# Mixture stage: expert weights loaded once per run of tiles that share an expert, with new routing tables and the bias and norm rows moved to the GpSimd queue

A Trainium2 kernel in raw Bass, reviewed for correctness before it was run.

## The reference

~~~python
import numpy as np
import jax
import jax.numpy as jnp
def _softmax(x, axis=-1):
    return jax.nn.softmax(x, axis=axis)
def _gelu(x):
    return jax.nn.gelu(x, approximate=True)
def _silu(x):
    return jax.nn.silu(x)
def _sigmoid(x):
    return jax.nn.sigmoid(x)
def _layernorm(x, axis=-1, eps=1e-05):
    m = jnp.mean(x, axis=axis, keepdims=True)
    v = jnp.var(x, axis=axis, keepdims=True)
    return (x - m) / jnp.sqrt(v + eps)
def _scatter_add(tgt, idx, src, axis=0):
    return tgt.at[idx].add(src)
def _segment_sum(src, seg, n):
    return jax.ops.segment_sum(src, seg, n)
kernel_name = 'mk_gnn_ffn_d1_gnn_r32_b03417'
def setup_inputs(seed: int=0):
    np.random.seed(seed)
    _w = jnp.asarray
    def _rec_inputs():
        import jax
        import jax.numpy as jnp
        _gk = jax.random.key(seed)
        x = -0.000364 + 1 * jax.random.normal(jax.random.fold_in(_gk, 1), (625, 768), jnp.float32)
        src = jax.random.randint(jax.random.fold_in(_gk, 2), (20000,), 0, 625, jnp.int32)
        dst = jnp.minimum((625 * jax.random.uniform(jax.random.fold_in(_gk, 3), (20000,)) ** 2.0).astype(jnp.int32), 19999)
        _o = jnp.argsort(dst, stable=True)
        src = src[_o]
        dst = dst[_o]
        return (x, src, dst)
    x, src, dst = _rec_inputs()
    def _L0_gnn_setup():
        import jax, jax.numpy as jnp
        import numpy as np
        N, E, DIM, HEADS = (625, 10000, 768, 8)
        HD = DIM // HEADS
        EPS = 1e-05
        def layer_norm(x, w, b):
            mu = jnp.mean(x, axis=-1, keepdims=True)
            var = jnp.var(x, axis=-1, keepdims=True)
            return (x - mu) * jax.lax.rsqrt(var + EPS) * w + b
        def gatv2(x, src, dst, Ws, bs, Wd, bd, attn):
            H, D = attn.shape
            fs = (x @ Ws + bs).reshape(-1, H, D)
            fd = (x @ Wd + bd).reshape(-1, H, D)
            e = jax.nn.leaky_relu(fs[src] + fd[dst], 0.2)
            logits = jnp.einsum('ehd,hd->eh', e, attn)
            m = jax.ops.segment_max(logits, dst, num_segments=N)
            ex = jnp.exp(logits - m[dst])
            denom = jax.ops.segment_sum(ex, dst, num_segments=N)
            alpha = ex / denom[dst]
            out = jax.ops.segment_sum(alpha[:, :, None] * fs[src], dst, num_segments=N)
            return jax.nn.elu(out)
        key = jax.random.key(seed)
        ks = jax.random.split(key, 10)
        s = 1.0 / np.sqrt(DIM)
        return {'x': jax.random.normal(ks[0], (N, DIM), jnp.float32), 'src': jax.random.randint(ks[1], (E,), 0, N, jnp.int32), 'dst': jax.random.randint(ks[2], (E,), 0, N, jnp.int32), 'W1s': jax.random.normal(ks[3], (DIM, DIM), jnp.float32) * s, 'b1s': jnp.zeros((DIM,), jnp.float32), 'W1d': jax.random.normal(ks[4], (DIM, DIM), jnp.float32) * s, 'b1d': jnp.zeros((DIM,), jnp.float32), 'attn1': jax.random.normal(ks[5], (HEADS, HD), jnp.float32) * s, 'ln1_w': jnp.ones((DIM,), jnp.float32), 'ln1_b': jnp.zeros((DIM,), jnp.float32), 'Wos': jax.random.normal(ks[6], (DIM, DIM), jnp.float32) * s, 'bos': jnp.zeros((DIM,), jnp.float32), 'Wod': jax.random.normal(ks[7], (DIM, DIM), jnp.float32) * s, 'bod': jnp.zeros((DIM,), jnp.float32), 'attno': jax.random.normal(ks[8], (1, DIM), jnp.float32) * s, 'lno_w': jnp.ones((DIM,), jnp.float32), 'lno_b': jnp.zeros((DIM,), jnp.float32)}
    _L0_gnn_all = _L0_gnn_setup()
    _L0_gnn_in = {k: v for k, v in _L0_gnn_all.items() if k in ('W1s', 'b1s', 'W1d', 'b1d', 'attn1', 'ln1_w', 'ln1_b', 'Wos', 'bos', 'Wod', 'bod', 'attno', 'lno_w', 'lno_b')}
    del _L0_gnn_all
    def _L0_ffn_setup():
        import jax, jax.numpy as jnp
        import numpy as np
        SEQ, BATCH, EMBED = (1024, 2, 768)
        E = 16
        FFN_H = 1536
        K_SHARED = 1
        K_ROUTE = 3
        LN_EPS = 1e-05
        NEG_INF = -1000000000.0
        key = jax.random.key(seed)
        ks = jax.random.split(key, 4)
        x = jax.random.normal(ks[0], (SEQ, BATCH, EMBED), dtype=jnp.float32)
        gate_w = jax.random.normal(ks[1], (EMBED, E), dtype=jnp.float32) * 0.02
        gate_b = jnp.zeros((E,), jnp.float32)
        fc1_w = jax.random.normal(ks[2], (E, EMBED, FFN_H), dtype=jnp.float32) * 0.02
        fc1_b = jnp.zeros((E, FFN_H), jnp.float32)
        ln_w = jnp.ones((E, FFN_H), jnp.float32)
        ln_b = jnp.zeros((E, FFN_H), jnp.float32)
        fc2_w = jax.random.normal(ks[3], (E, FFN_H, EMBED), dtype=jnp.float32) * 0.02
        fc2_b = jnp.zeros((E, EMBED), jnp.float32)
        return {'x': x, 'gate_w': gate_w, 'gate_b': gate_b, 'fc1_w': fc1_w, 'fc1_b': fc1_b, 'ln_w': ln_w, 'ln_b': ln_b, 'fc2_w': fc2_w, 'fc2_b': fc2_b}
    _L0_ffn_all = _L0_ffn_setup()
    _L0_ffn_in = {k: v for k, v in _L0_ffn_all.items() if k in ('gate_w', 'gate_b', 'fc1_w', 'fc1_b', 'ln_w', 'ln_b', 'fc2_w', 'fc2_b')}
    del _L0_ffn_all
    return {'x': x, 'src': src, 'dst': dst, 'L0_gnn_W1s': _L0_gnn_in['W1s'], 'L0_gnn_b1s': _L0_gnn_in['b1s'], 'L0_gnn_W1d': _L0_gnn_in['W1d'], 'L0_gnn_b1d': _L0_gnn_in['b1d'], 'L0_gnn_attn1': _L0_gnn_in['attn1'], 'L0_gnn_ln1_w': _L0_gnn_in['ln1_w'], 'L0_gnn_ln1_b': _L0_gnn_in['ln1_b'], 'L0_gnn_Wos': _L0_gnn_in['Wos'], 'L0_gnn_bos': _L0_gnn_in['bos'], 'L0_gnn_Wod': _L0_gnn_in['Wod'], 'L0_gnn_bod': _L0_gnn_in['bod'], 'L0_gnn_attno': _L0_gnn_in['attno'], 'L0_gnn_lno_w': _L0_gnn_in['lno_w'], 'L0_gnn_lno_b': _L0_gnn_in['lno_b'], 'L0_ffn_gate_w': _L0_ffn_in['gate_w'], 'L0_ffn_gate_b': _L0_ffn_in['gate_b'], 'L0_ffn_fc1_w': _L0_ffn_in['fc1_w'], 'L0_ffn_fc1_b': _L0_ffn_in['fc1_b'], 'L0_ffn_ln_w': _L0_ffn_in['ln_w'], 'L0_ffn_ln_b': _L0_ffn_in['ln_b'], 'L0_ffn_fc2_w': _L0_ffn_in['fc2_w'], 'L0_ffn_fc2_b': _L0_ffn_in['fc2_b']}
def reference(x, src, dst, L0_gnn_W1s, L0_gnn_b1s, L0_gnn_W1d, L0_gnn_b1d, L0_gnn_attn1, L0_gnn_ln1_w, L0_gnn_ln1_b, L0_gnn_Wos, L0_gnn_bos, L0_gnn_Wod, L0_gnn_bod, L0_gnn_attno, L0_gnn_lno_w, L0_gnn_lno_b, L0_ffn_gate_w, L0_ffn_gate_b, L0_ffn_fc1_w, L0_ffn_fc1_b, L0_ffn_ln_w, L0_ffn_ln_b, L0_ffn_fc2_w, L0_ffn_fc2_b):
    import jax
    import jax.numpy as jnp
    def _L0_gnn_ref(x, src, dst, W1s, b1s, W1d, b1d, attn1, ln1_w, ln1_b, Wos, bos, Wod, bod, attno, lno_w, lno_b):
        import jax, jax.numpy as jnp
        import numpy as np
        N, E, DIM, HEADS = (625, 10000, 768, 8)
        HD = DIM // HEADS
        EPS = 1e-05
        def layer_norm(x, w, b):
            mu = jnp.mean(x, axis=-1, keepdims=True)
            var = jnp.var(x, axis=-1, keepdims=True)
            return (x - mu) * jax.lax.rsqrt(var + EPS) * w + b
        def gatv2(x, src, dst, Ws, bs, Wd, bd, attn):
            H, D = attn.shape
            fs = (x @ Ws + bs).reshape(-1, H, D)
            fd = (x @ Wd + bd).reshape(-1, H, D)
            e = jax.nn.leaky_relu(fs[src] + fd[dst], 0.2)
            logits = jnp.einsum('ehd,hd->eh', e, attn)
            m = jax.ops.segment_max(logits, dst, num_segments=N)
            ex = jnp.exp(logits - m[dst])
            denom = jax.ops.segment_sum(ex, dst, num_segments=N)
            alpha = ex / denom[dst]
            out = jax.ops.segment_sum(alpha[:, :, None] * fs[src], dst, num_segments=N)
            return jax.nn.elu(out)
        h = gatv2(x, src, dst, W1s, b1s, W1d, b1d, attn1).reshape(N, DIM)
        h = layer_norm(h + x, ln1_w, ln1_b)
        out = gatv2(h, src, dst, Wos, bos, Wod, bod, attno).reshape(N, DIM)
        return layer_norm(out, lno_w, lno_b)
    def _L0_ffn_ref(x, gate_w, gate_b, fc1_w, fc1_b, ln_w, ln_b, fc2_w, fc2_b):
        import jax, jax.numpy as jnp
        import numpy as np
        SEQ, BATCH, EMBED = (1024, 2, 768)
        E = 16
        FFN_H = 1536
        K_SHARED = 1
        K_ROUTE = 3
        LN_EPS = 1e-05
        NEG_INF = -1000000000.0
        S, B, D = x.shape
        T = S * B
        xf = x.reshape(T, D)
        scores = xf @ gate_w + gate_b
        scores = scores.at[:, :K_SHARED].set(NEG_INF)
        probs = jax.nn.softmax(scores, axis=-1)
        topv, topi = jax.lax.top_k(probs, K_ROUTE)
        combine = jnp.zeros((T, E), xf.dtype)
        combine = combine.at[jnp.arange(T)[:, None], topi].add(topv)
        combine = combine.at[:, :K_SHARED].add(1.0)
        h = jnp.einsum('td,edh->eth', xf, fc1_w) + fc1_b[:, None, :]
        h = jax.nn.gelu(h, approximate=False)
        mu = h.mean(-1, keepdims=True)
        var = h.var(-1, keepdims=True)
        h = (h - mu) * jax.lax.rsqrt(var + LN_EPS) * ln_w[:, None, :] + ln_b[:, None, :]
        y = jnp.einsum('eth,ehd->etd', h, fc2_w) + fc2_b[:, None, :]
        out = jnp.einsum('te,etd->td', combine, y)
        return out.reshape(S, B, D)
    x = x + _L0_gnn_ref(_layernorm(x, axis=-1), src, dst, L0_gnn_W1s, L0_gnn_b1s, L0_gnn_W1d, L0_gnn_b1d, L0_gnn_attn1, L0_gnn_ln1_w, L0_gnn_ln1_b, L0_gnn_Wos, L0_gnn_bos, L0_gnn_Wod, L0_gnn_bod, L0_gnn_attno, L0_gnn_lno_w, L0_gnn_lno_b)
    x = x + _L0_ffn_ref(_layernorm(x, axis=-1)[None], L0_ffn_gate_w, L0_ffn_gate_b, L0_ffn_fc1_w, L0_ffn_fc1_b, L0_ffn_ln_w, L0_ffn_ln_b, L0_ffn_fc2_w, L0_ffn_fc2_b)[0]
    return x
_drawn_inputs = setup_inputs
def setup_inputs(seed=0):
    import zlib
    import numpy as np
    out = dict(_drawn_inputs(seed))
    spreads = {'L0_gnn_b1s': (0.0, 0.1),
     'L0_gnn_b1d': (0.0, 0.8),
     'L0_gnn_ln1_w': (1.0, 0.2),
     'L0_gnn_ln1_b': (0.0, 0.1),
     'L0_gnn_bos': (0.0, 0.1),
     'L0_gnn_bod': (0.0, 0.392),
     'L0_gnn_lno_w': (1.0, 0.2),
     'L0_gnn_lno_b': (0.0, 0.1),
     'L0_ffn_gate_b': (0.0, 0.1),
     'L0_ffn_fc1_b': (0.0, 0.1),
     'L0_ffn_ln_w': (1.0, 0.2),
     'L0_ffn_ln_b': (0.0, 0.1),
     'L0_ffn_fc2_b': (0.0, 0.1)}
    factors = {'L0_gnn_W1d': 3.143}
    for name, (base, spread) in spreads.items():
        noise = np.random.default_rng([zlib.crc32(name.encode()), seed]).standard_normal(out[name].shape)
        drawn = base * np.exp(spread * noise) if base else spread * noise
        out[name] = jnp.asarray(drawn.astype(out[name].dtype))
    for name, factor in factors.items():
        out[name] = (out[name] * factor).astype(out[name].dtype)
    return out
~~~

## The kernel before

This version passed the check below.

Parts that the change does not touch are left out, as marked.

~~~python
import concourse.bass as bass
from concourse import mybir
from contextlib import ExitStack, contextmanager
F32 = mybir.dt.float32
F16 = mybir.dt.float16
I32 = mybir.dt.int32
ALU = mybir.AluOpType
ACT = mybir.ActivationFunctionType
AX = mybir.AxisListType
N, D, E_GNN = 625, 768, 20000
P, T = 125, 5
ET = E_GNN // P
KD = D // 128
HALF = D // 2
SLOPE, EPS = 0.2, 1e-5
ABSENT = -1e30
TRASH = N * N
G = 8
LAG_B, LAG_S = 2, 5
X, FF = 16, 1536
TOP = 3
KF = FF // 128
S = 128
SHARED = (N + S - 1) // S
MAXT = SHARED + (N * TOP + X * (S - 1)) // S
MINT = SHARED + (N * TOP + S - 1) // S
NTAB = MAXT + 1
@contextmanager
def stage(nc):
    used = []
    def sem(name):
        used.append(nc.alloc_semaphore(name))
# ... lines 33 to 44 left out
def gnn_moe(nc, a, out):
    top = ExitStack()
    with top:
        def sb(name, shape, dt=F32, ctx=top):
            return ctx.enter_context(nc.sbuf_tensor(name, shape, dt))
        def dram(name, shape, dt=F32):
            return nc.dram_tensor(name, shape, dt, kind="Internal").ap()
        bank = [top.enter_context(nc.psum_tensor(f"bank{i}", [128, 512], F32)) for i in range(8)]
# ... lines 53 to 74 left out
def graph_layers(nc, a, gnn, sb, dram, bank, x_rows, ident, eps, before, ones, slot_out):
# ... lines 76 to 98 left out
    with stage(nc) as (prep, sem):
# ... lines 100 to 112 left out
        with nc.Block() as block:
# ... lines 114 to 131 left out
            @block.gpsimd
            def _(pool):
                nc.gpsimd.memset(absent[:], ABSENT).then_inc(absent_ok, 1)
                link = Chain(pool, pool_chain)
# ... lines 136 to 146 left out
                nc.gpsimd.iota(src_iota[:], pattern=[[1, N]], base=0, channel_multiplier=0,
                               allow_small_or_imprecise_dtypes=True).then_inc(const_ok, 1)
            @block.scalar
            def _(act):
                act.dma_start(ends[:, 0, :], a["src"].rearrange("(p t) -> p t", p=P)).then_inc(ends_in, 16)
                act.dma_start(ends[:, 1, :], a["dst"].rearrange("(p t) -> p t", p=P)).then_inc(ends_in, 16)
                act.wait_ge(const_ok, 1)
                act.wait_ge(var_ok, 1)
                nc.scalar.activation(std[:], mv[:, :, 1], ACT.Sqrt, bias=eps[0:P, :]).then_inc(prep_act, 1)
            @block.vector
            def _(dve):
# ... lines 158 to 173 left out
                with dve.Fori(0, ET // 8) as g:
                    for b in range(2):
                        dve.wait_ge(keys_turned, 2 * g + b)
                        nc.vector.tensor_copy(key_col[:, b, :], key[:, bass.ds(g * 8 + 4 * b, 4)]).then_inc(cols_ok, 1)
                    for b in range(2):
                        dve.wait_ge(keys_turned, 2 * g + b + 1)
# ... lines 180 to 203 left out
    for k in range(2):
        H = heads[k]
        HD = D // H
        Ws, Wd, bs, bd, attn, ln_w, ln_b = inputs(k)
        with stage(nc) as (project, sem):
# ... lines 209 to 215 left out
            with nc.Block() as block:
# ... lines 217 to 228 left out
                def _(act):
                    for c, v in enumerate((bs, bd, attn, ln_w, ln_b)):
                        flat = v if len(v.shape) == 1 else v.rearrange("h d -> (h d)")
                        act.dma_start(vecs[:, c, :], flat.partition_broadcast(P)).then_inc(vec_in, 16)
                    for n in range(2 * T):
                        act.wait_ge(turned, n + 1)
# ... lines 235 to 262 left out
                def _(dve):
# ... lines 264 to 267 left out
                    for n in range(2 * T):
# ... lines 269 to 284 left out
                        nc.vector.tensor_reduce(table_rows[:, n % 4, D:D + H],
                                                prod[:].rearrange("p (h d) -> p h d", h=H),
                                                AX.X, ALU.add).then_inc(tab_row_ok, 1)
                        dve.wait_ge(tab_row_ok, n + 1)
        with stage(nc) as (edges, sem):
# ... lines 290 to 298 left out
            if k == 0:
                hot = sb("hot", [P, 2, 2, N], F16, edges)
                hot_ok, counted = sem("hot_ok"), sem("counted")
                REST = N - 512
            with nc.Block() as block:
                @block.gpsimd
                def _(pool):
                    def copy_idx(u, n):
                        nc.gpsimd.tensor_copy(idx[:, u, :], edge_idx[:, bass.ds(n, 1), :]
                                              .rearrange("p o c -> p (o c)")).then_inc(idx_ok, 1)
                    def gather_source(u, n, g, again):
                        copy_idx(u, n)
                        pool.wait_ge(idx_ok, n + 1)
                        if again:
                            pool.wait_ge(logit_ok, n + 1 - G)
                        nc.gpsimd.sem_inc(go, 1)
                        nc.gpsimd.indirect_dma_start(
                            z[:, u, :], None, fs_tab[k],
                            bass.IndirectOffsetOnAxis(ap=idx[:, u, 0:1], axis=0)).then_inc(src_in[u], 16)
                    def add_destination(u, g):
                        pool.wait_ge(src_in[u], g * 16 + 16)
                        nc.gpsimd.sem_inc(go, 1)
                        nc.gpsimd.indirect_dma_start(
# ... lines 322 to 324 left out
                    def scatter(u, n):
                        pool.wait_ge(logit_ok, n + 1)
                        pool.wait_ge(scattered, n * 16)
                        nc.gpsimd.sem_inc(go, 1)
                        nc.gpsimd.indirect_dma_start(
                            logit_tab[k], bass.IndirectOffsetOnAxis(ap=idx[:, u, 2:3], axis=0),
                            logit[:, u, :], None).then_inc(scattered, 16)
                    for u in range(G):
                        gather_source(u, u, 0, False)
# ... lines 334 to 347 left out
                    for u in range(LAG_S):
                        scatter(G - LAG_S + u, ET - LAG_S + u)
                    pool.wait_ge(scattered, 16 * ET)
                @block.vector
                def _(dve):
                    def reduce_tile(u, n, g, again):
                        b = u % 2
                        if k == 0:
                            if again or u >= 2:
                                dve.wait_ge(counted, n - 1)
                            for c in range(2):
                                nc.vector.tensor_scalar(hot[:, b, c, :], src_iota[:], end_f[:, c, bass.ds(n, 1)],
                                                        None, ALU.is_equal).then_inc(hot_ok, 1)
                        dve.wait_ge(sum_in[u], g * 16 + 16)
                        if again:
# ... lines 363 to 367 left out
                        else:
                            nc.vector.scalar_tensor_tensor(out=relu[:, b, :], in0=z[:, u, 0:D], scalar=0.0,
                                                           in1=attn_s[:, 1, :], op0=ALU.max,
                                                           op1=ALU.mult).then_inc(relu_ok, 1)
                            dve.wait_ge(relu_ok, n + 1)
                            nc.vector.tensor_reduce(part[:, b, :], relu[:, b, :].rearrange("p (h d) -> p h d", h=H),
                                                    AX.X, ALU.add).then_inc(part_ok, 1)
                        dve.wait_ge(part_ok, n + 1)
                        nc.vector.tensor_tensor(logit[:, u, :], part[:, b, :], z[:, u, D:D + H],
# ... lines 377 to 407 left out
        with stage(nc) as (attend, sem):
            LEAD, RING = min(2, H), 4
            HEADS = T * H
# ... lines 411 to 423 left out
            with nc.Block() as block:
# ... lines 425 to 490 left out
                def _(dve):
                    link = Chain(dve, achain)
                    def maxima(t):
# ... lines 494 to 496 left out
                        nc.vector.tensor_reduce(negmax[:, t % 2, :], pair[:, t % 2].rearrange("p s h -> p h s"),
                                                AX.X, ALU.max, negate=True).then_inc(max_ok, 1)
                    def weigh(n):
                        t, h = divmod(n, H)
# ... lines 501 to 504 left out
                    def finish(t):
# ... lines 506 to 509 left out
                        for c in range(2):
                            hh = max(H // 2, 1)
                            scale = rden[:, (c * hh) % H:(c * hh) % H + hh]
                            nc.vector.tensor_tensor(
                                o[:, c * HALF:(c + 1) * HALF].rearrange("p (h d) -> p h d", h=hh),
                                bank[2 * (t % 2) + c][0:P, 0:HALF].rearrange("p (h d) -> p h d", h=hh),
                                scale.unsqueeze(2).to_broadcast([P, hh, HALF // hh]), ALU.mult).then_inc(mul_ok, 1)
                        dve.wait_ge(mul_ok, 2 * t + 2)
                        nc.vector.tensor_scalar(o_neg[:], o[:], 0.0, None, ALU.min).then_inc(neg_ok, 1)
                        dve.wait_ge(elu_ok, t + 1)
                        link(nc.vector.scalar_tensor_tensor(out=o[:], in0=o[:], scalar=0.0, in1=o_neg[:],
# ... lines 521 to 524 left out
                        else:
                            link(nc.vector.tensor_scalar(res[:, t, :], o[:], -1.0, None, ALU.add))
                        row_stats(nc, link, res[:, t, :], D, stats, mv[:, t, :])
                    maxima(0)
                    for n in range(HEADS):
# ... lines 530 to 532 left out
                        weigh(n)
                        if n >= H and h == min(1, H - 1):
                            finish(t - 1)
                    finish(T - 1)
# ... lines 537 to 540 left out
                    for t in range(T):
                        link(nc.vector.scalar_tensor_tensor(out=res[:, t, :], in0=res[:, t, :], scalar=mv[:, t, 0:1],
                                                            in1=vecs[:, 3, :], op0=ALU.subtract, op1=ALU.mult))
                        link(nc.vector.scalar_tensor_tensor(out=res[:, t, :], in0=res[:, t, :],
                                                            scalar=rstd[:, t:t + 1], in1=vecs[:, 4, :],
                                                            op0=ALU.mult, op1=ALU.add))
                        if k == 1:
                            link(nc.vector.tensor_tensor(x_rows[:, t, :], x_rows[:, t, :], res[:, t, :], ALU.add))
def mixture(nc, a, out, moe, sb, dram, bank, x_rows, ident, eps, before, ones, slot_out):
    def mb(name, shape, dt=F32):
        return sb(name, shape, dt, moe)
    gate_w, gate_b, fc1_w, fc1_b, ln_w, ln_b, fc2_w, fc2_b = (
        a["L0_ffn_" + n] for n in ("gate_w", "gate_b", "fc1_w", "fc1_b", "ln_w", "ln_b", "fc2_w", "fc2_b"))
    token_rows = dram("token_rows", (N, D))
    slot_token = dram("slot_token", (NTAB * S, 1), I32)
    topv = mb("topv", [P, TOP, T])
    slot_i = mb("slot_i", [P, TOP * T], I32)
    tile_expert = mb("tile_expert", [1, NTAB], I32)
    last_tile = mb("last_tile", [1, 1], I32)
    with stage(nc) as (route, sem):
        def rb(name, shape, dt=F32):
            return sb(name, shape, dt, route)
        xf = rb("xf", [P, T, D])
        xfT = rb("xfT", [128, KD, N])
        gw = rb("gw", [128, KD, X])
        gbias = rb("gbias", [P, X])
        mv, stats = rb("r_mv", [P, T, 2]), rb("r_stats", [P, 2, 6])
        std, rstd = rb("r_std", [P, T]), rb("r_rstd", [P, T])
        pr = rb("pr", [P, T, X])
        m = rb("m", [P, T])
        eq = rb("eq", [P, T, X])
        chosen = rb("chosen", [P, TOP, T, X])
        sel = rb("sel", [P, T, X])
        pos = rb("pos", [P, T, X])
        total = rb("total", [P, X])
        tiles = rb("tiles", [P, X])
        more = rb("more", [P, X])
        ends = rb("tile_ends", [P, X])
        one_x = rb("one_x", [P, X])
        iota_x = rb("iota_x", [P, X])
        iota_j = rb("iota_j", [1, NTAB])
        at_or_past = rb("at_or_past", [1, NTAB, X])
        expert_f = rb("expert_f", [1, NTAB])
        slot_f = rb("slot_f", [P, TOP, T])
        token_id = rb("token_id", [P, T], I32)
        first_f = rb("first_f", [NTAB, S])
        row_is_shared = rb("row_is_shared", [NTAB, S])
        first_i = rb("first_i", [NTAB, S], I32)
        g_in, r_chain, r_var, r_std, xf_ok, x_out = (sem(s) for s in ("g_in", "r_chain", "r_var", "r_std_ok", "xf_ok", "x_out"))
        r_turned, xfT_ok, score_ok, sel_ok, pos_ok, exp_in, exp_out, r_const, r_pool = (
            sem(s) for s in ("r_turned", "xfT_ok", "score_ok", "sel_ok", "pos_ok", "exp_in", "exp_out", "r_const", "r_pool"))
        first_ok, first_out, slots_ok, slot_out_ok = (sem(s) for s in ("first_ok", "first_out", "slots_ok", "slot_out_ok"))
        with nc.Block() as block:
            @block.sync
            def _(sp):
                sp.dma_start(gw[:], gate_w.rearrange("(k p) e -> p k e", p=128)).then_inc(g_in, 16)
                sp.dma_start(gbias[:], gate_b.partition_broadcast(P)).then_inc(g_in, 16)
                sp.wait_ge(first_ok, 1)
                sp.dma_start(slot_token.rearrange("(j s) o -> j (s o)", s=S), first_i[:]).then_inc(first_out, 16)
                sp.wait_ge(xf_ok, T)
                sp.dma_start(token_rows.rearrange("(t p) d -> p t d", p=P), xf[:]).then_inc(x_out, 16)
                sp.wait_ge(x_out, 16)
            @block.gpsimd
            def _(pool):
                link = Chain(pool, r_pool)
                link(nc.gpsimd.iota(iota_x[:], pattern=[[1, X]], base=0, channel_multiplier=0,
                                    allow_small_or_imprecise_dtypes=True))
                link(nc.gpsimd.iota(iota_j[:], pattern=[[1, NTAB]], base=0, channel_multiplier=0,
                                    allow_small_or_imprecise_dtypes=True))
                link(nc.gpsimd.iota(token_id[:], pattern=[[P, T]], base=0, channel_multiplier=1))
                link(nc.gpsimd.iota(first_f[:], pattern=[[1, S]], base=0, channel_multiplier=S,
                                    allow_small_or_imprecise_dtypes=True))
                link(nc.gpsimd.memset(one_x[:], 1.0))
                nc.gpsimd.memset(row_is_shared[:], 1.0).then_inc(r_const, 1)
                pool.wait_ge(first_out, 16)
                pool.wait_ge(slots_ok, 1)
                for n in range(TOP * T):
                    if n:
                        pool.wait_ge(slot_out_ok, 16 * n)
                    nc.gpsimd.indirect_dma_start(
                        slot_token, bass.IndirectOffsetOnAxis(ap=slot_i[:, n:n + 1], axis=0),
                        token_id[:, n % T:n % T + 1], None).then_inc(slot_out_ok, 16)
                pool.wait_ge(slot_out_ok, 16 * TOP * T)
            @block.scalar
            def _(act):
# ... lines 626 to 662 left out
            def _(dve):
# ... lines 664 to 670 left out
                for t in range(T):
                    nc.vector.tensor_scalar(xf[:, t, :], x_rows[:, t, :], mv[:, t, 0:1], rstd[:, t:t + 1],
                                            ALU.subtract, ALU.mult).then_inc(xf_ok, 1)
                dve.wait_ge(r_const, 1)
                link(nc.vector.tensor_scalar(row_is_shared[:], first_f[:], float(SHARED * S), None, ALU.is_lt))
# ... lines 676 to 684 left out
                nc.vector.tensor_tensor(pr[:], pr[:], m[:].unsqueeze(2).to_broadcast([P, T, X]),
                                        ALU.subtract).then_inc(exp_in, 1)
                dve.wait_ge(exp_out, 1)
                link(nc.vector.tensor_reduce(m[:], pr[:], AX.X, ALU.add))
                link(nc.vector.reciprocal(m[:], m[:]))
                link(nc.vector.tensor_tensor(pr[:], pr[:], m[:].unsqueeze(2).to_broadcast([P, T, X]), ALU.mult))
                for c in range(TOP):
                    link(nc.vector.tensor_reduce(topv[:, c, :], pr[:], AX.X, ALU.max))
                    link(nc.vector.tensor_tensor(eq[:], pr[:], topv[:, c, :].unsqueeze(2).to_broadcast([P, T, X]),
                                                 ALU.is_lt))
                    link(nc.vector.tensor_scalar(eq[:], eq[:], float(X), None, ALU.mult))
                    link(nc.vector.tensor_tensor(eq[:], eq[:], iota_x[:].unsqueeze(1).to_broadcast([P, T, X]), ALU.add))
                    link(nc.vector.tensor_reduce(m[:], eq[:], AX.X, ALU.min))
                    link(nc.vector.tensor_tensor(chosen[:, c], iota_x[:].unsqueeze(1).to_broadcast([P, T, X]),
                                                 m[:].unsqueeze(2).to_broadcast([P, T, X]), ALU.is_equal))
                    link(nc.vector.scalar_tensor_tensor(out=pr[:], in0=chosen[:, c], scalar=-4.0, in1=pr[:],
                                                        op0=ALU.mult, op1=ALU.add))
                link(nc.vector.tensor_tensor(sel[:], chosen[:, 0], chosen[:, 1], ALU.add))
                nc.vector.tensor_tensor(sel[:], sel[:], chosen[:, 2], ALU.add).then_inc(sel_ok, 1)
                dve.wait_ge(pos_ok, 1)
                link(nc.vector.tensor_copy(total[:], bank[6][0:P, 0:X]))
                link(nc.vector.tensor_scalar(tiles[:], total[:], 0.0, None, ALU.is_gt))
                for c in range(1, SHARED):
                    link(nc.vector.tensor_scalar(more[:], total[:], float(c * S), None, ALU.is_gt))
                    link(nc.vector.tensor_tensor(tiles[:], tiles[:], more[:], ALU.add))
                link(nc.vector.tensor_tensor_scan(ends[:], one_x[:], tiles[:], float(SHARED), ALU.mult, ALU.add))
                link(nc.vector.tensor_tensor(more[:], ends[:], tiles[:], ALU.subtract))
                link(nc.vector.tensor_scalar(more[:], more[:], float(S), None, ALU.mult))
                link(nc.vector.tensor_tensor(pos[:], bank[5][0:P, 0:T * X].rearrange("p (t e) -> p t e", t=T),
                                             more[:].unsqueeze(1).to_broadcast([P, T, X]), ALU.add))
                for c in range(TOP):
                    link(nc.vector.tensor_tensor(eq[:], chosen[:, c], pos[:], ALU.mult))
                    link(nc.vector.tensor_reduce(slot_f[:, c, :], eq[:], AX.X, ALU.add))
                nc.vector.tensor_copy(slot_i[:], slot_f[:].rearrange("p c t -> p (c t)")).then_inc(slots_ok, 1)
                link(nc.vector.tensor_tensor(at_or_past[:], ends[0:1, :].unsqueeze(1).to_broadcast([1, NTAB, X]),
                                             iota_j[:].unsqueeze(2).to_broadcast([1, NTAB, X]), ALU.is_le))
                link(nc.vector.tensor_reduce(expert_f[:], at_or_past[:], AX.X, ALU.add))
                link(nc.vector.tensor_scalar(expert_f[:], expert_f[:], float(X - 1), None, ALU.min))
                link(nc.vector.tensor_copy(tile_expert[:], expert_f[:]))
                link(nc.vector.tensor_scalar(last_tile[:], ends[0:1, X - 1:X], -1.0, None, ALU.add))
    with stage(nc) as (ff, sem):
        def fb(name, shape, dt=F32):
            return sb(name, shape, dt, ff)
        w1 = fb("w1", [128, KF // 2, FF])
        w2 = fb("w2", [128, KF, D])
        xg = fb("xg", [S, D])
        slot_idx = fb("slot_idx", [S, 1], I32)
        xgT = fb("xgT", [128, KD, S])
        h = fb("h", [S, FF])
        hn = fb("hn", [S, FF])
        hT = fb("hT", [128, KF, S])
        y = fb("y", [S, D])
        row1 = fb("row1", [1, 3 * FF])
        row2 = fb("row2", [1, D])
        all1 = fb("all1", [S, 3 * FF])
        all2 = fb("all2", [S, D])
        mv, stats = fb("e_mv", [S, 2]), fb("e_stats", [S, 3, 6])
        std, rstd = fb("e_std", [S, 1]), fb("e_rstd", [S, 1])
        w1_in = [sem(f"w1_in{c}") for c in range(KD)]
        w2_in = [sem(f"w2_in{c}") for c in range(KD)]
        row1_in, row2_in, idx_in, xg_in, y_out, go = (sem(s) for s in ("row1_in", "row2_in", "idx_in", "xg_in", "y_out", "e_go"))
        w1_used, w2_used, x_turned, xgT_ok, h_ok, h_turned, hT_ok, y_ok = (
            sem(s) for s in ("w1_used", "w2_used", "x_turned", "xgT_ok", "h_ok", "h_turned", "hT_ok", "y_ok"))
        go_sp, go_dve, go_act = sem("go_sp"), sem("go_dve"), sem("go_act")
        all1_ok, all2_ok, biased, gelu_ok, stat_ok, aggr_ok, std_ok, rstd_ok, centred, hn_ok, y_sb = (
            sem(s) for s in ("all1_ok", "all2_ok", "biased", "gelu_ok", "stat_ok", "aggr_ok", "e_std_ok", "rstd_ok",
                             "centred", "hn_ok", "y_sb"))
        with nc.Block() as block:
            def final_tile(eng):
                return eng.value_load(last_tile[0:1, 0:1], min_val=MINT - 1, max_val=MAXT - 1)
            @block.sync
            def _(sp):
                def expert(j):
                    return sp.value_load(tile_expert[0:1, bass.ds(j, 1)], min_val=0, max_val=X - 1)
                def load_w1(j, e, again):
                    for c in range(KD):
                        if again:
                            sp.wait_ge(w1_used, (j - 1) * KD + c + 1)
                            sp.sem_inc(go_sp, 1)
                        sp.dma_start(w1[:, c, :], fc1_w[bass.ds(e, 1), c * 128:(c + 1) * 128, :]
                                     .rearrange("o p n -> (o p) n")).then_inc(w1_in[c], 16)
                    if again:
                        sp.wait_ge(all1_ok, j)
                        sp.sem_inc(go_sp, 1)
                    for c, v in enumerate((fc1_b, ln_w, ln_b)):
                        sp.dma_start(row1[:, c * FF:(c + 1) * FF], v[bass.ds(e, 1), :]).then_inc(row1_in, 16)
                def load_w2(j, e, again):
                    for c in range(KD):
                        if again:
                            sp.wait_ge(w2_used, (j - 1) * KD + c + 1)
                            sp.sem_inc(go_sp, 1)
                        sp.dma_start(w2[:, 2 * c:2 * c + 2, :], fc2_w[bass.ds(e, 1), c * 256:(c + 1) * 256, :]
                                     .rearrange("o (k p) n -> (o p) k n", p=128)).then_inc(w2_in[c], 16)
                    if again:
                        sp.wait_ge(all2_ok, j)
                        sp.sem_inc(go_sp, 1)
                    sp.dma_start(row2[:], fc2_b[bass.ds(e, 1), :]).then_inc(row2_in, 16)
                end = final_tile(sp)
                load_w1(0, expert(0), False)
                load_w2(0, expert(0), False)
                load_w1(1, expert(1), True)
                with sp.Fori(1, end + 1) as j:
                    load_w1(j + 1, expert(j + 1), True)
                    load_w2(j, expert(j), True)
                for c in range(KD):
                    sp.wait_ge(w1_in[c], (end + 2) * 16)
                sp.sem_inc(go_sp, 1)
                sp.wait_ge(row1_in, (end + 2) * 48)
                sp.sem_inc(go_sp, 1)
            @block.gpsimd
            def _(pool):
                def gather(j, again):
                    if again:
                        pool.wait_ge(x_turned, j)
                    nc.gpsimd.sem_inc(go, 1)
                    nc.gpsimd.dma_start(slot_idx[:], slot_token[bass.ds(j * S, S), :]).then_inc(idx_in, 16)
                    pool.wait_ge(idx_in, 16 * (j + 1))
                    nc.gpsimd.sem_inc(go, 1)
                    nc.gpsimd.indirect_dma_start(xg[:], None, token_rows,
                                                 bass.IndirectOffsetOnAxis(ap=slot_idx[:, 0:1], axis=0)).then_inc(xg_in, 16)
                def spread1(j, again):
                    if again:
                        pool.wait_ge(hn_ok, j)
                    pool.wait_ge(row1_in, 48 * (j + 1))
                    nc.gpsimd.sem_inc(go, 1)
                    nc.gpsimd.partition_broadcast(all1[:], row1[:]).then_inc(all1_ok, 1)
                def spread2(j, again):
                    if again:
                        pool.wait_ge(y_sb, 2 * j)
                    pool.wait_ge(row2_in, 16 * (j + 1))
                    nc.gpsimd.sem_inc(go, 1)
                    nc.gpsimd.partition_broadcast(all2[:], row2[:]).then_inc(all2_ok, 1)
                end = final_tile(pool)
                gather(0, False)
                spread1(0, False)
                spread2(0, False)
                gather(1, True)
                with pool.Fori(1, end + 1) as j:
                    spread1(j, True)
                    gather(j + 1, True)
                    spread2(j, True)
                pool.wait_ge(hn_ok, end + 1)
                pool.wait_ge(row1_in, 48 * (end + 2))
                nc.gpsimd.sem_inc(go, 1)
                nc.gpsimd.partition_broadcast(all1[:], row1[:]).then_inc(all1_ok, 1)
                pool.wait_ge(xg_in, 16 * (end + 2))
            @block.tensor
            def _(pe):
                def turn_tokens(j, again):
                    pe.wait_ge(xg_in, 16 * (j + 1))
                    for c in range(KD):
                        last = nc.tensor.transpose(bank[5 + c // 4][:, (c % 4) * S:(c % 4 + 1) * S],
                                                   xg[:, c * 128:(c + 1) * 128], ident[:])
                    last.then_inc(x_turned, 1)
                def first_product(j, slices, again):
                    for c in slices:
                        pe.wait_ge(w1_in[c], 16 * (j + 1))
                        if c == 0:
                            pe.wait_ge(xgT_ok, 2 * (j + 1))
                            if again:
                                pe.wait_ge(biased, 3 * j)
                        for b in range(3):
                            last = nc.tensor.matmul(bank[b][:], xgT[:, c, :], w1[:, c, b * 512:(b + 1) * 512],
                                                    start=(c == 0), stop=(c == KD - 1))
                        last.then_inc(w1_used, 1)
                def turn_hidden(j):
                    pe.wait_ge(hn_ok, j + 1)
                    pe.wait_ge(xgT_ok, 2 * (j + 2))
                    for b in range(3):
                        for u in range(4):
                            c = 4 * b + u
                            last = nc.tensor.transpose(bank[5 + b][:, u * S:(u + 1) * S],
                                                       hn[:, c * 128:(c + 1) * 128], ident[:])
                        last.then_inc(h_turned, 1)
                def second_product(j, slices, again):
                    for c in slices:
                        if c % 2 == 0:
                            pe.wait_ge(w2_in[c // 2], 16 * (j + 1))
                        if c % 4 == 0:
                            pe.wait_ge(hT_ok, 3 * j + c // 4 + 1)
                        if c == 0 and again:
                            pe.wait_ge(y_sb, 2 * j)
                        for b in range(2):
                            last = nc.tensor.matmul(bank[3 + b][:, 0:HALF], hT[:, c, :],
                                                    w2[:, c, b * HALF:(b + 1) * HALF],
                                                    start=(c == 0), stop=(c == KF - 1))
                        if c % 2:
                            last.then_inc(w2_used, 1)
                end = final_tile(pe)
                turn_tokens(0, False)
                first_product(0, range(KD), False)
                turn_tokens(1, True)
                def step(j, again):
                    first_product(j, range(0, 4), True)
                    turn_hidden(j - 1)
                    first_product(j, range(4, KD), True)
                    second_product(j - 1, range(0, 8), again)
                    pe.wait_ge(hT_ok, 3 * j)
                    turn_tokens(j + 1, True)
                    second_product(j - 1, range(8, KF), again)
                step(1, False)
                with pe.Fori(2, end + 1) as j:
                    step(j, True)
                turn_hidden(end)
                second_product(end, range(KF), True)
            @block.scalar
            def _(act):
                def copy_tokens(j):
                    act.wait_ge(x_turned, j + 1)
                    act.wait_ge(w1_used, j * KD)
                    nc.scalar.copy(xgT[:, 0:4, :].rearrange("p k s -> p (k s)"), bank[5][:]).then_inc(xgT_ok, 1)
                    nc.scalar.copy(xgT[:, 4:6, :].rearrange("p k s -> p (k s)"), bank[6][:, 0:2 * S]).then_inc(xgT_ok, 1)
                def hidden(j):
                    for b in range(3):
                        act.wait_ge(biased, 3 * j + b + 1)
                        nc.scalar.activation(h[:, b * 512:(b + 1) * 512], h[:, b * 512:(b + 1) * 512],
                                             ACT.Gelu).then_inc(gelu_ok, 1)
                    act.wait_ge(aggr_ok, j + 1)
                    nc.scalar.activation(std[:], mv[:, 1:2], ACT.Sqrt, bias=eps[:]).then_inc(std_ok, 1)
                def copy_hidden(j, again):
                    for b in range(3):
                        act.wait_ge(h_turned, 3 * j + b + 1)
                        if again:
                            act.wait_ge(w2_used, j * KD)
                        nc.scalar.copy(hT[:, 4 * b:4 * b + 4, :].rearrange("p k s -> p (k s)"),
                                       bank[5 + b][:]).then_inc(hT_ok, 1)
                def store(j):
                    act.wait_ge(y_sb, 2 * (j + 1))
                    act.dma_start(slot_out[bass.ds(j * S, S), :], y[:]).then_inc(y_out, 16)
                end = final_tile(act)
                copy_tokens(0)
                hidden(0)
# ... lines 917 to 926 left out
                store(end)
                act.wait_ge(y_out, 16 * (end + 1))
                act.sem_inc(go_act, 1)
            @block.vector
            def _(dve):
                def hidden(j, again):
                    dve.wait_ge(all1_ok, j + 1)
                    dve.wait_ge(w1_used, KD * (j + 1))
                    if again:
                        dve.wait_ge(hn_ok, j)
                    for b in range(3):
                        nc.vector.tensor_tensor(h[:, b * 512:(b + 1) * 512], bank[b][:],
                                                all1[:, b * 512:(b + 1) * 512], ALU.add).then_inc(biased, 1)
                    for b in range(3):
                        dve.wait_ge(gelu_ok, 3 * j + b + 1)
# ... lines 942 to 948 left out
                    nc.vector.scalar_tensor_tensor(out=h[:], in0=h[:], scalar=mv[:, 0:1], in1=all1[:, FF:2 * FF],
                                                   op0=ALU.subtract, op1=ALU.mult).then_inc(centred, 1)
                    dve.wait_ge(std_ok, j + 1)
                    nc.vector.reciprocal(rstd[:], std[:]).then_inc(rstd_ok, 1)
# ... lines 953 to 956 left out
                    nc.vector.scalar_tensor_tensor(out=hn[:], in0=h[:], scalar=rstd[:, 0:1], in1=all1[:, 2 * FF:3 * FF],
                                                   op0=ALU.mult, op1=ALU.add).then_inc(hn_ok, 1)
                def output(j, again):
                    dve.wait_ge(all2_ok, j + 1)
                    dve.wait_ge(w2_used, KD * (j + 1))
                    if again:
                        dve.wait_ge(y_out, 16 * j)
# ... lines 964 to 974 left out
    with stage(nc) as (last_stage, sem):
# ... lines 976 to 979 left out
        with nc.Block() as block:
# ... lines 981 to 987 left out
            @block.gpsimd
            def _(pool):
                for t in range(T):
                    for c in range(TOP):
# ... lines 992 to 996 left out
            def _(dve):
                link = Chain(dve, f_chain)
                dve.wait_ge(shared_in, 16)
                for t in range(T):
                    link(nc.vector.tensor_tensor(x_rows[:, t, :], x_rows[:, t, :], shared[:, t, :], ALU.add))
                    dve.wait_ge(slots_in[t], 16 * TOP)
                    for c in range(TOP):
                        last = nc.vector.scalar_tensor_tensor(out=x_rows[:, t, :], in0=gathered[:, c * T + t, :],
# ... lines 1005 to 1009 left out
def kernel(**inputs):
# ... lines 1011 to 1016 left out
    for name in inputs:
        v = _np.ascontiguousarray(inputs[name])
        arrays[f"in_{name}"] = v
        args[name] = nc.dram_tensor(f"in_{name}", v.shape, _mybir.dt.from_np(v.dtype), kind="ExternalInput").ap()
    out = nc.dram_tensor("out_0", (N, D), F32, kind="ExternalOutput").ap()
# ... lines 1022 to 1025 left out
~~~

## The change

Tiles of one expert are consecutive, so reloading `w1` and `w2` for every 128-slot tile moves the same bytes several times. The routing stage now also builds three tables: each tile's group, each group's expert, and the last tile before each group. SP loads weights once per group, and TensorE waits on the group's load count instead of the tile's. The small per-tile rows (`fc1_b`, `ln_w`, `ln_b`, `fc2_b`) move to the GpSimd queue beside the broadcasts that consume them.

~~~diff
--- before.py
+++ after.py
@@ -555,9 +555,13 @@
     slot_token = dram("slot_token", (NTAB * S, 1), I32)
     topv = mb("topv", [P, TOP, T])
     slot_i = mb("slot_i", [P, TOP * T], I32)
     tile_expert = mb("tile_expert", [1, NTAB], I32)
+    tile_group = mb("tile_group", [1, NTAB], I32)
+    group_expert = mb("group_expert", [1, X + 1], I32)
+    group_before = mb("group_before", [1, X + 1], I32)
     last_tile = mb("last_tile", [1, 1], I32)
+    last_group = mb("last_group", [1, 1], I32)
     with stage(nc) as (route, sem):
         def rb(name, shape, dt=F32):
             return sb(name, shape, dt, route)
         xf = rb("xf", [P, T, D])
@@ -580,8 +584,13 @@
         iota_x = rb("iota_x", [P, X])
         iota_j = rb("iota_j", [1, NTAB])
         at_or_past = rb("at_or_past", [1, NTAB, X])
         expert_f = rb("expert_f", [1, NTAB])
+        some = rb("some", [P, X])
+        ordinal = rb("ordinal", [P, X])
+        in_group = rb("in_group", [1, X + 1, X])
+        weighted = rb("weighted", [1, X + 1, X])
+        group_f = rb("group_f", [1, X + 1])
         slot_f = rb("slot_f", [P, TOP, T])
         token_id = rb("token_id", [P, T], I32)
         first_f = rb("first_f", [NTAB, S])
         row_is_shared = rb("row_is_shared", [NTAB, S])
@@ -721,8 +730,29 @@
                 link(nc.vector.tensor_reduce(expert_f[:], at_or_past[:], AX.X, ALU.add))
                 link(nc.vector.tensor_scalar(expert_f[:], expert_f[:], float(X - 1), None, ALU.min))
                 link(nc.vector.tensor_copy(tile_expert[:], expert_f[:]))
                 link(nc.vector.tensor_scalar(last_tile[:], ends[0:1, X - 1:X], -1.0, None, ALU.add))
+                link(nc.vector.tensor_scalar(some[:], tiles[:], 1.0, None, ALU.min))
+                link(nc.vector.tensor_tensor_scan(ordinal[:], one_x[:], some[:], 0.0, ALU.mult, ALU.add))
+                link(nc.vector.tensor_copy(last_group[:], ordinal[0:1, X - 1:X]))
+                link(nc.vector.tensor_tensor(more[:], ends[:], tiles[:], ALU.subtract))
+                link(nc.vector.tensor_tensor(at_or_past[:], more[0:1, :].unsqueeze(1).to_broadcast([1, NTAB, X]),
+                                             iota_j[:].unsqueeze(2).to_broadcast([1, NTAB, X]), ALU.is_le))
+                link(nc.vector.tensor_tensor(at_or_past[:], at_or_past[:],
+                                             some[0:1, :].unsqueeze(1).to_broadcast([1, NTAB, X]), ALU.mult))
+                link(nc.vector.tensor_reduce(expert_f[:], at_or_past[:], AX.X, ALU.add))
+                link(nc.vector.tensor_copy(tile_group[:], expert_f[:]))
+                link(nc.vector.tensor_tensor(in_group[:], ordinal[0:1, :].unsqueeze(1).to_broadcast([1, X + 1, X]),
+                                             iota_j[:, 0:X + 1].unsqueeze(2).to_broadcast([1, X + 1, X]), ALU.is_equal))
+                link(nc.vector.tensor_tensor(in_group[:], in_group[:],
+                                             some[0:1, :].unsqueeze(1).to_broadcast([1, X + 1, X]), ALU.mult))
+                for table, value in ((group_expert, iota_x), (group_before, more)):
+                    link(nc.vector.tensor_tensor(weighted[:], in_group[:],
+                                                 value[0:1, :].unsqueeze(1).to_broadcast([1, X + 1, X]), ALU.mult))
+                    link(nc.vector.tensor_reduce(group_f[:], weighted[:], AX.X, ALU.add))
+                    if table is group_before:
+                        link(nc.vector.tensor_scalar(group_f[:], group_f[:], -1.0, 0.0, ALU.add, ALU.max))
+                    link(nc.vector.tensor_copy(table[:], group_f[:]))
     with stage(nc) as (ff, sem):
         def fb(name, shape, dt=F32):
             return sb(name, shape, dt, ff)
         w1 = fb("w1", [128, KF // 2, FF])
@@ -753,47 +783,46 @@
             def final_tile(eng):
                 return eng.value_load(last_tile[0:1, 0:1], min_val=MINT - 1, max_val=MAXT - 1)
             @block.sync
             def _(sp):
-                def expert(j):
-                    return sp.value_load(tile_expert[0:1, bass.ds(j, 1)], min_val=0, max_val=X - 1)
-                def load_w1(j, e, again):
+                def load_w1(e, before):
                     for c in range(KD):
-                        if again:
-                            sp.wait_ge(w1_used, (j - 1) * KD + c + 1)
+                        if before is not None:
+                            sp.wait_ge(w1_used, before * KD + c + 1)
                             sp.sem_inc(go_sp, 1)
                         sp.dma_start(w1[:, c, :], fc1_w[bass.ds(e, 1), c * 128:(c + 1) * 128, :]
                                      .rearrange("o p n -> (o p) n")).then_inc(w1_in[c], 16)
-                    if again:
-                        sp.wait_ge(all1_ok, j)
-                        sp.sem_inc(go_sp, 1)
-                    for c, v in enumerate((fc1_b, ln_w, ln_b)):
-                        sp.dma_start(row1[:, c * FF:(c + 1) * FF], v[bass.ds(e, 1), :]).then_inc(row1_in, 16)
-                def load_w2(j, e, again):
+                def load_w2(e, before):
                     for c in range(KD):
-                        if again:
-                            sp.wait_ge(w2_used, (j - 1) * KD + c + 1)
+                        if before is not None:
+                            sp.wait_ge(w2_used, before * KD + c + 1)
                             sp.sem_inc(go_sp, 1)
                         sp.dma_start(w2[:, 2 * c:2 * c + 2, :], fc2_w[bass.ds(e, 1), c * 256:(c + 1) * 256, :]
                                      .rearrange("o (k p) n -> (o p) k n", p=128)).then_inc(w2_in[c], 16)
-                    if again:
-                        sp.wait_ge(all2_ok, j)
-                        sp.sem_inc(go_sp, 1)
-                    sp.dma_start(row2[:], fc2_b[bass.ds(e, 1), :]).then_inc(row2_in, 16)
-                end = final_tile(sp)
-                load_w1(0, expert(0), False)
-                load_w2(0, expert(0), False)
-                load_w1(1, expert(1), True)
-                with sp.Fori(1, end + 1) as j:
-                    load_w1(j + 1, expert(j + 1), True)
-                    load_w2(j, expert(j), True)
-                for c in range(KD):
-                    sp.wait_ge(w1_in[c], (end + 2) * 16)
-                sp.sem_inc(go_sp, 1)
-                sp.wait_ge(row1_in, (end + 2) * 48)
-                sp.sem_inc(go_sp, 1)
+                def row_of(table, g, top):
+                    return sp.value_load(table[0:1, bass.ds(g, 1)], min_val=0, max_val=top)
+                groups = sp.value_load(last_group[0:1, 0:1], min_val=TOP, max_val=X)
+                load_w1(0, None)
+                load_w2(0, None)
+                load_w1(row_of(group_expert, 1, X - 1), row_of(group_before, 1, MAXT - 1))
+                with sp.Fori(1, groups) as g:
+                    e, before = row_of(group_expert, g, X - 1), row_of(group_before, g, MAXT - 1)
+                    e_next, before_next = row_of(group_expert, g + 1, X - 1), row_of(group_before, g + 1, MAXT - 1)
+                    load_w2(e, before)
+                    load_w1(e_next, before_next)
+                load_w2(row_of(group_expert, groups, X - 1), row_of(group_before, groups, MAXT - 1))
             @block.gpsimd
             def _(pool):
+                def load_rows(j, again1, again2):
+                    e = pool.value_load(tile_expert[0:1, bass.ds(j, 1)], min_val=0, max_val=X - 1)
+                    if again1:
+                        pool.wait_ge(all1_ok, j)
+                    if again2:
+                        pool.wait_ge(all2_ok, j)
+                    pool.sem_inc(go, 1)
+                    for c, v in enumerate((fc1_b, ln_w, ln_b)):
+                        nc.gpsimd.dma_start(row1[:, c * FF:(c + 1) * FF], v[bass.ds(e, 1), :]).then_inc(row1_in, 16)
+                    nc.gpsimd.dma_start(row2[:], fc2_b[bass.ds(e, 1), :]).then_inc(row2_in, 16)
                 def gather(j, again):
                     if again:
                         pool.wait_ge(x_turned, j)
                     nc.gpsimd.sem_inc(go, 1)
@@ -814,32 +843,36 @@
                     pool.wait_ge(row2_in, 16 * (j + 1))
                     nc.gpsimd.sem_inc(go, 1)
                     nc.gpsimd.partition_broadcast(all2[:], row2[:]).then_inc(all2_ok, 1)
                 end = final_tile(pool)
+                load_rows(0, False, False)
                 gather(0, False)
                 spread1(0, False)
                 spread2(0, False)
+                load_rows(1, True, True)
                 gather(1, True)
                 with pool.Fori(1, end + 1) as j:
                     spread1(j, True)
                     gather(j + 1, True)
                     spread2(j, True)
-                pool.wait_ge(hn_ok, end + 1)
+                    load_rows(j + 1, True, True)
                 pool.wait_ge(row1_in, 48 * (end + 2))
-                nc.gpsimd.sem_inc(go, 1)
-                nc.gpsimd.partition_broadcast(all1[:], row1[:]).then_inc(all1_ok, 1)
+                pool.wait_ge(row2_in, 16 * (end + 2))
                 pool.wait_ge(xg_in, 16 * (end + 2))
+                pool.sem_inc(go, 1)
             @block.tensor
             def _(pe):
                 def turn_tokens(j, again):
                     pe.wait_ge(xg_in, 16 * (j + 1))
                     for c in range(KD):
                         last = nc.tensor.transpose(bank[5 + c // 4][:, (c % 4) * S:(c % 4 + 1) * S],
                                                    xg[:, c * 128:(c + 1) * 128], ident[:])
                     last.then_inc(x_turned, 1)
-                def first_product(j, slices, again):
+                def group(j):
+                    return pe.value_load(tile_group[0:1, bass.ds(j, 1)], min_val=0, max_val=X)
+                def first_product(j, g, slices, again):
                     for c in slices:
-                        pe.wait_ge(w1_in[c], 16 * (j + 1))
+                        pe.wait_ge(w1_in[c], 16 * (g + 1))
                         if c == 0:
                             pe.wait_ge(xgT_ok, 2 * (j + 1))
                             if again:
                                 pe.wait_ge(biased, 3 * j)
@@ -855,12 +888,12 @@
                             c = 4 * b + u
                             last = nc.tensor.transpose(bank[5 + b][:, u * S:(u + 1) * S],
                                                        hn[:, c * 128:(c + 1) * 128], ident[:])
                         last.then_inc(h_turned, 1)
-                def second_product(j, slices, again):
+                def second_product(j, g, slices, again):
                     for c in slices:
                         if c % 2 == 0:
-                            pe.wait_ge(w2_in[c // 2], 16 * (j + 1))
+                            pe.wait_ge(w2_in[c // 2], 16 * (g + 1))
                         if c % 4 == 0:
                             pe.wait_ge(hT_ok, 3 * j + c // 4 + 1)
                         if c == 0 and again:
                             pe.wait_ge(y_sb, 2 * j)
@@ -871,23 +904,24 @@
                         if c % 2:
                             last.then_inc(w2_used, 1)
                 end = final_tile(pe)
                 turn_tokens(0, False)
-                first_product(0, range(KD), False)
+                first_product(0, 0, range(KD), False)
                 turn_tokens(1, True)
                 def step(j, again):
-                    first_product(j, range(0, 4), True)
+                    g, g_before = group(j), group(j - 1)
+                    first_product(j, g, range(0, 4), True)
                     turn_hidden(j - 1)
-                    first_product(j, range(4, KD), True)
-                    second_product(j - 1, range(0, 8), again)
+                    first_product(j, g, range(4, KD), True)
+                    second_product(j - 1, g_before, range(0, 8), again)
                     pe.wait_ge(hT_ok, 3 * j)
                     turn_tokens(j + 1, True)
-                    second_product(j - 1, range(8, KF), again)
+                    second_product(j - 1, g_before, range(8, KF), again)
                 step(1, False)
                 with pe.Fori(2, end + 1) as j:
                     step(j, True)
                 turn_hidden(end)
-                second_product(end, range(KF), True)
+                second_product(end, group(end), range(KF), True)
             @block.scalar
             def _(act):
                 def copy_tokens(j):
                     act.wait_ge(x_turned, j + 1)
~~~

## The check

The check is the build for the chip, then a run in the instruction-level simulator with its race detector on. The run must end, and the outputs must be finite and agree with the reference within bounds. The ways it can end:

A. it passes
B. a data race: two accesses to the same memory (SBUF, PSUM or DRAM) that nothing orders, a PSUM bank conflict among them
C. a semaphore race: a wait that different increments can meet, or an increment or clear that is not ordered with a wait and can change what the wait sees
D. deadlock or hang: instructions wait on each other for ever, whether the build finds the cycle, the simulator stops, or the run times out
E. NaN or inf turns up in an output or on the way
F. wrong values: finite, but they differ from the reference by more than the check allows
G. a read of memory that was never written or still holds another tile's data, or an access out of bounds
H. the build refuses the kernel: no space, an operand or instruction that the hardware rules do not allow, or a check of the builder such as low-precision accumulation
I. the chip stops the program with an error

## The review, before the run

**Tables.** The constants are SHARED = 5, MAXT = 35, MINT = 20, NTAB = 36.
- `ends` starts its scan at 5. Expert 0 is never routed to, so tiles 0 to 4 are the shared group.
- `more` is recomputed as `ends - tiles`, after its earlier scaled use was chained into `pos`. It holds start tiles.
- `tile_group[j]` counts non-empty experts whose start is at most j. It is 0 for j < 5 and 1 at j = 5.
- `in_group` picks exactly one expert for each g from 1 to `last_group`, because it is masked by `some`.
- `group_before[1]` is 5 - 1 = 4. The max with 0 only affects unused entries.
- All values are small integers in fp32, copied exactly to I32, and every element is written. Each operation goes through `link`.

**Index ranges.** `groups` lies in 3 to 15, under a declared maximum of 16. `Fori(1, groups)` makes g + 1 at most 16, inside tables of X + 1 = 17. GpSimd reads `tile_expert` at `end + 1`, at most 35 of 36, which the earlier SP loop already did. The local name `before` in the SP function shadows the outer tensor only there and is assigned before use.

**`w1` (SP writes, TensorE reads).**
- RAW: `pe.wait_ge(w1_in[c], 16 * (g + 1))`. Each group adds 16 once per slice, so later tiles of a group find the wait already met.
- WAR: `sp.wait_ge(w1_used, before * KD + c + 1)`. TensorE adds KD = 6 per tile, so this is slice c of the previous group's last tile.
- Two loads on one `w1_in[c]` never overlap, since the next load follows a matmul that waited on the earlier one.

**`w2`.** There are six increments of `w2_used` per tile, one per odd c, and six chunks. The same count holds. The increment sits on the last matmul of the pair.

**Deadlock on the SP order.** SP issues w1(0), w2(0), w1(1), then w2(g), w1(g+1) in the loop, then the last w2.
- w2(g) waits for the second product of tile start(g) - 1. TensorE runs it in step start(g), after a first product that needs only w1(g).
- w1(g+1) waits for the first product of group g's last tile. That precedes the step that needs w1(g+1).
- A one-tile group has start(g+1) = start(g) + 1. w2(g) is released by the end of step start(g), so w1(g+1) still arrives.

**Rows on GpSimd.** `load_rows(j + 1, True, True)` waits for `all1_ok` and `all2_ok` at j + 1, so both broadcasts have finished reading `row1` and `row2`. `spread1` waits for 48(j + 1) and `spread2` for 16(j + 1). Loads run for tiles 0 to `end + 1`, which matches the closing waits of 48(end + 2) and 16(end + 2). The new waits are on broadcasts GpSimd has already issued, so no new cycle forms. `gather(j + 1)` still precedes `spread2(j)`, so TensorE can finish the second product that `spread2` depends on.

**Drain at stage end.** SP no longer loads past the last tile, so its old closing waits are not needed. TensorE waits on every weight load, including the last group through `group(end)`. The extra final `all1` broadcast is gone, and DVE waits only up to `end + 1`.

**Ordering formerly supplied by per-tile weight waits.** These hazards have their own waits:
- Banks 0–2 use `biased`.
- Banks 3–4 use `y_sb`.
- Banks 5–7 use `xgT_ok` and `hT_ok`.
- `xgT` uses `w1_used`, `hT` uses `w2_used`, and `xg` uses `x_turned`.

**Build.** The new SBUF is a few KB in the routing stage and about 300 bytes beyond it. Static `bass.ds(0, 1)` in the first weight loads matches integer use elsewhere. DVE operands all start at partition 0. GpSimd already issues a DMA with a register-held DRAM offset for `slot_idx`.

**Least trusted place.** The runtime-valued waits built from `group_before` and `tile_group` deserve least trust, along with the extra registers on SP and TensorE. An off-by-one there would overwrite live weights or hang, but the counts agree.

Chances: A 0.88, B 0.03, C 0.02, D 0.02, E 0.005, F 0.015, G 0.01, H 0.015, I 0.005.

Forecast: A.

## The result

The version passed the check.

## Why

The change keeps two counts apart. Weight loads are counted per group and consumption is counted per tile, and the tables convert one into the other. The simulator run with its race detector passed. It decides that the version holds on the checked inputs. The reasons below come from reading the code.

**`w1` and `w2` are ready before use.** TensorE waits `pe.wait_ge(w1_in[c], 16 * (g + 1))`, where `g` is `tile_group[j]`. SP adds 16 per slice and group, so the first tile of a group waits and later tiles find the count already met. Dropping the `+ 1` would let a group's first tile multiply by the previous group's weights while they are being replaced.

**`w1` and `w2` are free before reload.** SP waits `sp.wait_ge(w1_used, before * KD + c + 1)`. For group 1, `group_before` is 5 - 1 = 4, so slice 0 waits for 4 · 6 + 1 = 25. That is tile 4's first `w1_used` increment. Without the `-1.0` in the table, SP would wait for a product of tile 5, and that product waits for this very load. The run would hang. A smaller entry would let SP overwrite weights still in use.

**Successive loads on one semaphore stay separate.** The next load into slice c waits for a matmul that itself waited for the full 16 of the previous load.

**SP's issue order does not lock.** `load_w2(e, before)` precedes `load_w1(e_next, before_next)`. The w2 load of group g needs the second product of the tile before the group. TensorE runs that product in the step of the group's first tile, after a first product whose only weights are w1 of group g. A one-tile group therefore still gets the next w1 in time.

**The tables are exact.** `more` was multiplied by S earlier and is recomputed as `ends - tiles`. With the scaled values, every start would be at least 5 · 128 = 640, `tile_group` would be 0 everywhere, and TensorE would stop waiting for later weights. The `some` mask matters because an empty expert that follows a non-empty one shares its ordinal. Unmasked, their indices would be summed in `group_expert`.

**The rows on GpSimd.** `load_rows(j + 1, True, True)` waits for `all1_ok` and `all2_ok` at j + 1, so `row1` and `row2` have been read before they are refilled. The row load for tile j + 1 now follows `spread2(j, True)`, which waits on `y_sb`. This adds no new dependency on `y_sb` to `spread1` of the next trip, since the earlier version also placed it after `spread2(j, True)` on the same queue, and that version passed. `gather(j + 1, True)` still comes before `spread2(j, True)`. TensorE needs that gather to finish the product behind `y_sb`.

**The ends match.** Row loads cover tiles 0 to `end + 1`, which meets `48 * (end + 2)` and `16 * (end + 2)`. The last weight loads are awaited by TensorE through `group(end)`.

The evidence does not settle other routings: group counts or run lengths that the checked inputs did not produce are not run. The slips described here are also not run. The VectorE main loop of this stage is left out above.

## On a chip

The simulator pass does not show the chip's real timing, nor whether fewer weight loads shorten the run; nothing shown measures either. The three `row1` loads share one semaphore, and the DMA page warns that only a full count means all data landed; by the code, `spread1` waits for the full 48 per tile before reading.

## The review in hindsight

The forecast was right. The deciding step was to convert each group-based wait into concrete tile counts: `group_before[1]` is 4, six increments of `w1_used` and `w2_used` per tile, and one load of 16 per slice and group. Tracing a one-tile group then closed the deadlock question for SP's order.

One argument could be fuller. For the rows the review wrote "The new waits are on broadcasts GpSimd has already issued, so no new cycle forms." That holds for those two waits, since the waits of each broadcast stand before it in the queue. It does not cover the load's new place: `spread2` waits on `pe`'s and VectorE's progress through `pool.wait_ge(y_sb, 2 * j)`, and the row load now sits behind it. The review's next sentence, on `gather(j + 1)`, shows that TensorE can still reach that product. A further reason is the queue order of the earlier version. There `spread1` of the next trip already followed `spread2` of the current one, so placing the row load between them adds no dependency on `y_sb` that `all1` did not have.

## What to carry to other kernels

When a load moves from once per tile to once per group, write out both conversions: which load count a tile needs, and which tile's consumption frees the buffer for the next group. Check them at the first group boundary and for a group of one tile, where an index one too high waits on its own result.
When a load moves to another engine's queue, compare what now stands before it in that queue with what stood before its consumer earlier. A wait on a semaphore that several DMAs in flight together share should ask for the total of all of them. Check also that no later DMA on that semaphore can be in flight before the wait is met, unless its issue follows a wait for the full count of the earlier ones, because the DMA page describes a wait that passed early on a later DMA's increments.
